# A change to a kernel

A Trainium2 kernel in raw Bass. Each change is traced through the code before it is run; then its result is given, and at the end why.

## The inputs

From the reference program:

~~~python
kernel_name = 'mk_gnn_preln_d2_gnn_r8_21e7b8'
~~~

The reference program's inputs, by name, type and shape:

~~~text
x: float32 [12500, 256]
src: int32 [200000]
dst: int32 [200000]
edge_weight: float32 [200000]
edge_weight1: float32 [200000, 1]
L0_gnn_weight: float32 [256, 256]
L1_gnn_Wq: float32 [256, 256]
L1_gnn_bq: float32 [256]
L1_gnn_Wk: float32 [256, 256]
L1_gnn_bk: float32 [256]
L1_gnn_Wv: float32 [256, 256]
L1_gnn_bv: float32 [256]
L1_gnn_Wo: float32 [256, 256]
L1_gnn_bo: float32 [256]
~~~

## The kernel

This version passes the check below. Parts that the changes do not touch are left out, as marked.

~~~python
from contextlib import ExitStack
import numpy as np
import concourse.bass as bass
from concourse import mybir
P = 128
N = 12500
E = 200000
D = 256
NH = 8
NB = 98
NLAST = N - (NB - 1) * P
T = 1563
J = T + NB - 1
JP = 13 * P
W = 8
NW = -(-J // W)
KVW = 256 + NH * 33
ROW = 257
BIG = 1.0e30
SCALE = float(np.float32(1.0) / np.sqrt(np.float32(32.0)))
F32 = mybir.dt.float32
I32 = mybir.dt.int32
BF16 = mybir.dt.bfloat16
ALU = mybir.AluOpType
ACT = mybir.ActivationFunctionType
AX = mybir.AxisListType
class Engine:
    def __init__(self, sem):
        self.sem = sem
        self.count = 0
        self.todo = []
        self.seen = {}
    def waits(self, tokens):
        for t in tokens:
            if t is None:
                continue
            sem, value = t
            if self.seen.get(id(sem), 0) < value:
                self.seen[id(sem)] = value
                self.todo.append(lambda e, sem=sem, value=value: e.wait_ge(sem, value))
    def op(self, fn, *tokens):
        self.waits(tokens)
        self.count += 1
        sem = self.sem
        self.todo.append(lambda e: fn(e).then_inc(sem, 1))
        return (sem, self.count)
    def do(self, fn, *tokens):
        self.waits(tokens)
        self.todo.append(fn)
class Slot:
    def __init__(self, sem):
        self.sem = sem
        self.count = 0
    def dma(self, eng, fn, *tokens):
        eng.waits(tokens)
        self.count += 16
        sem = self.sem
        eng.todo.append(lambda e: fn(e).then_inc(sem, 16))
        return (sem, self.count)
    @property
    def token(self):
        return (self.sem, self.count)
def build(nc, x, src, dst, edge_weight, weight, Wq, bq, Wk, bk, Wv, bv, Wo, bo, out, dump=None):
    def dram(name, shape, dt=F32):
        return nc.dram_tensor(name, shape, dt, kind="Internal").ap()
# ... lines 66 to 77 left out
    x1t = dram("x1t", (NB * P, D))
    with ExitStack() as top:
        top.enter_context(nc.allow_non_contiguous_dma(reason="vectors of one element per partition"))
        def mksem(name):
            return top.enter_context(nc.semaphore(name))
        def sb(stack, name, shape, dt=F32):
            return stack.enter_context(nc.sbuf_tensor(name, shape, dt))
        psum = [top.enter_context(nc.psum_tensor(f"ps{i}", [P, 512], F32)) for i in range(8)]
        iota = sb(top, "iota", [P, P])
        ident = sb(top, "ident", [P, P])
# ... lines 88 to 94 left out
        by_pool = ("fg", "cg", "kv", "ms", "sc")
        def phase(name, program, slots, kept=always):
            with ExitStack() as stack:
                eng = {k: Engine(mksem(f"{name}_{k}")) for k in ("pe", "dve", "act", "pool", "sp")}
                slot = {}
                used = [0, 0]
                for k, n in slots.items():
                    q = k in by_pool
                    while len(kept[q]) < used[q] + n:
                        kept[q].append(Slot(mksem(f"{name}_dma{int(q)}_{len(kept[q])}")))
                    slot[k] = kept[q][used[q]:used[q] + n]
                    used[q] += n
                program(stack, eng, slot)
                block = stack.enter_context(nc.Block())
                for key, deco in (("pe", block.tensor), ("dve", block.vector), ("act", block.scalar),
                                  ("pool", block.gpsimd), ("sp", block.sync)):
                    def run(e, todo=eng[key].todo):
                        for fn in todo:
                            fn(e)
                    deco(run)
        def four(kept, e, name):
            if "regs" not in kept:
                kept["regs"] = [e.alloc_register(f"{name}{i}") for i in range(4)]
            return kept["regs"]
        def bcast(ap, n):
            return ap.rearrange("p (a b) -> p a b", a=1).to_broadcast([P, n, ap.shape[-1]])
        def rows_of(ap, n=P):
            return ap.rearrange("p (j a) -> p j a", a=1).to_broadcast([P, ap.shape[-1], n])
        def pipeline(stages, n):
            for t in range(n + len(stages) - 1):
                for k in reversed(range(len(stages))):
                    if 0 <= t - k < n:
                        stages[k](t - k)
        def histogram(stack, en, keyT, ready, name, more=None):
            pe, dve = en["pe"], en["dve"]
            hot = sb(stack, f"hot{name}", [P, 3, W, P], BF16)
            C = sb(stack, f"C{name}", [P, JP])
# ... lines 132 to 163 left out
            return C, base, t_base, t_C
        def rank(en, hot, C, t, bank, *tokens):
            pe = en["pe"]
            pe.op(lambda e: e.matmul(psum[bank][:, 0:P], lhsT=trib[:, :], rhs=hot, start=True, stop=False), *tokens)
            return pe.op(lambda e: e.matmul(psum[bank][:, 0:P], lhsT=C[:, t:t + 1].to_broadcast([P, P]),
                                            rhs=ident[:, :], start=False, stop=True))
# ... lines 170 to 180 left out
            def one(t):
                o = dve.op(lambda e: e.tensor_scalar(hot[:, t % 4, :], iota[:, :], keyf[:, t:t + 1], None,
                                                     ALU.is_equal), free[t % 4], kf)
                held[t] = rank(en, hot[:, t % 4, :], C, t, t % 2, o, bank[t % 2], t_C)
            def two(t):
                nonlocal r
                r = bank[t % 2] = free[t % 4] = dve.op(lambda e: e.tensor_tensor_reduce(
                    scr[:, t % 2, :], hot[:, t % 4, :], psum[t % 2][:, 0:P], 1.0, 0.0, ALU.mult, ALU.add,
                    pos[:, t:t + 1]), held.pop(t))
# ... lines 190 to 226 left out
        def start(stack, en, sl):
# ... lines 228 to 257 left out
            dve.op(lambda e: e.tensor_copy(unsorted[:, :], psum[0][0:1, 0:1]), a)
            sp.waits([c.token for c in sl["cp"]])
        phase("start", start, {"cp": 3, "ld": 3})
        def sort_pass(k):
            def program(stack, en, sl):
# ... lines 263 to 301 left out
                if k == 1:
# ... lines 303 to 312 left out
                    done.append(l)
                sp.waits(done)
            return program
        with nc.If(nc.values_load(unsorted[0:1, 0:1], min_val=0, max_val=E) > 0):
            phase("sort0", sort_pass(0), {"ld": 1, "sc": 8}, unless_sorted)
            phase("sort1", sort_pass(1), {"ld": 1, "sc": 8}, unless_sorted)
        def prep(stack, en, sl):
# ... lines 320 to 340 left out
            def load_rows(slot, dst_ap, vec, *tok):
                slot.dma(sp, lambda e: e.dma_start(dst_ap(slice(0, P), slice(0, 12), P),
                                                   vec[0:full].rearrange("(c p e) -> p c e", p=P, e=P)), *tok)
                slot.dma(sp, lambda e: e.dma_start(dst_ap(slice(0, 26), 12, P),
                                                   vec[full:rest].rearrange("(p e) -> p e", e=P)))
                slot.dma(sp, lambda e: e.dma_start(dst_ap(slice(26, 27), 12, 64),
                                                   vec[rest:E].rearrange("(p e) -> p e", e=64)))
# ... lines 348 to 380 left out
            for q in (pe, dve, act, pool, sp):
                q.waits([dt, t_fields, prev[0], prev[1]])
            first.close()
            crow = sb(stack, "crow", [P, 13, P])
            def stats():
                free = [None] * 4
                last = None
                for b in range(NB):
                    a = dve.op(lambda e, b=b: e.bn_stats(stt[:, b % 4, :], h[:, b, :]), xl[b], free[b % 4])
                    last = free[b % 4] = dve.op(lambda e, b=b: e.bn_aggr(mv[:, b, :], stt[:, b % 4, :]), a)
                norm_all(dve, act, mv, sc, epst, last, t_eps)
                for b in range(NB):
                    act.op(lambda e, b=b: e.activation(h[:, b, :], h[:, b, :], ACT.Relu, bias=sc[:, 2, b:b + 1],
                                                       scale=sc[:, 1, b:b + 1]), (dve.sem, dve.count))
# ... lines 395 to 403 left out
            dt = gen2.dma(sp, lambda e: e.dma_start(starts.rearrange("(c p) e -> p c e", p=P), crow[:, :, :]),
                          prev[0], prev[1], t_fields)
            sp.waits([dt, gen.token])
        def norm_all(dve, act, mv, sc, epst, *tok):
            a = act.op(lambda e: e.activation(sc[:, 0, :], mv[:, :, 1], ACT.Sqrt, bias=epst[:, :], scale=1.0), *tok)
            a = dve.op(lambda e: e.reciprocal(sc[:, 1, :], sc[:, 0, :]), a)
            return dve.op(lambda e: e.scalar_tensor_tensor(out=sc[:, 2, :], in0=mv[:, :, 0], scalar=-1.0,
                                                           in1=sc[:, 1, :], op0=ALU.mult, op1=ALU.mult), a)
# ... lines 412 to 414 left out
        def l0a(stack, en, sl):
            pe, dve, act, pool, sp = (en[k] for k in ("pe", "dve", "act", "pool", "sp"))
            (gen,), (gen2,) = sl["gen"], sl["gen2"]
            NM = 3 * W
            NT = 20
# ... lines 420 to 431 left out
                fg = sb(pre, "fg", [P, 2, 5 * P])
# ... lines 433 to 465 left out
            for q in (pe, dve, act, pool, sp):
                q.waits([b3, b5, *psfree, *fgfree, g])
            Ob = sb(stack, "Ob0", [P, 2, W, P], BF16)
            Os = sb(stack, "Os0", [P, 2, W, P], BF16)
            OT = sb(stack, "OT0", [P, NT, P])
# ... lines 471 to 497 left out
            def onehots(w):
                n = min(W, J - w * W)
                j0 = w * W
                obtok[w] = dve.op(lambda e: e.tensor_tensor(
                    Ob[:, w % 2, 0:n, :], bcast(iotab[:, :], n), rows_of(dloc[:, j0:j0 + n]), ALU.is_equal),
                    otok.get((j0 - W) // 4 - 1))
                ostok[w] = dve.op(lambda e: e.tensor_tensor(
                    Os[:, w % 2, 0:n, :], bcast(iotab[:, :], n), rows_of(sdig[:, j0:j0 + n]), ALU.is_equal),
                    ranked.get(j0 - W - 1))
            def columns(j):
                if j >= J:
                    return
                psb = psum[0][:, :].bitcast(BF16)
                w = j // W
                for i in range(4):
                    t = pe.op(lambda e, i=i: e.transpose(psb[:, i * P:(i + 1) * P], Ob[:, w % 2, j % W + i, :],
                                                         identb[:, :]), obtok[w], bank[0])
                bank[0] = otok[j // 4] = act.op(lambda e: e.copy(
                    OT[:, j % NT:j % NT + 4, :], psb[:, 0:4 * P].rearrange("p (j n) -> p j n", n=P)), t,
                    hedone.get(j - NT + 3))
            def products(j):
                if j % 4 == 0:
                    m = min(4, J - j)
                    def ld(e):
                        r = four(vals, e, "l0a")
                        e.load(r[:m], brow[0:1, j:j + m])
                        vals["v"] = [e.snap(x, min_val=0, max_val=NB - 1) for x in r[:m]]
# ... lines 525 to 531 left out
                rktok[j] = rank(en, Os[:, j // W % 2, j % W, :], Cp, j, k2, ostok[j // W], bank[k2])
            def weigh(j):
                k = 1 + j % 3
                scaled[j] = bank[k] = act.op(lambda e: e.activation(mt[:, j % NM, 0:D], psum[k][:, 0:D], ACT.Copy,
                                                                    scale=wT[:, j:j + 1]),
                                             hetok.pop(j), mfree[j % NM])
                k2 = 4 + j % 3
                r = ranked[j] = bank[k2] = scrfree[j % 2] = dve.op(lambda e: e.tensor_tensor_reduce(
                    scr[:, j % 2, :], Os[:, j // W % 2, j % W, :], psum[k2][:, 0:P], 1.0, 0.0, ALU.mult, ALU.add,
                    pos[:, j // W % 2, j % W:j % W + 1]), rktok.pop(j), pos_free[j // W % 2], scrfree[j % 2])
                if j % W == W - 1 or j == J - 1:
                    w = j // W
                    n = j % W + 1
                    j0 = w * W
                    s0 = j0 % NM
                    c = dve.op(lambda e: e.tensor_copy(mt[:, s0:s0 + n, D], sT[:, j0:j0 + n]), *mfree[s0:s0 + n])
                    a = pos_free[w % 2] = dve.op(lambda e: e.tensor_tensor(
                        posI[:, w % 3, 0:n], pos[:, w % 2, 0:n], msk[:, j0:j0 + n], ALU.add), r, *mfree[s0:s0 + n])
                    for i in range(n):
                        mfree[s0 + i] = sl["ms"][s0 + i].dma(pool, lambda e, i=i: e.indirect_dma_start(
                            msgs, bass.IndirectOffsetOnAxis(ap=posI[:, w % 3, i:i + 1], axis=0),
                            mt[:, s0 + i, :], None, bounds_check=E - 1, oob_is_err=False), scaled[j0 + i], c, a)
# ... lines 554 to 556 left out
            def step(j):
                if j % W == 2 and j // W + 1 < NW:
                    onehots(j // W + 1)
                    columns(j + 6)
                if j % W == 5:
                    columns(j + 7)
                products(j)
            pipeline([step, lambda j: None, weigh], J)
            dt = finish_pairs()
            pool.waits(mfree)
            sp.waits([dt, t_z])
        phase("l0a", l0a, {"gen": 1, "gen2": 1, "fg": 2, "cg": 2, "ms": 3 * W})
        hstack.close()
        def l0b(stack, en, sl):
# ... lines 571 to 576 left out
            bias = sb(stack, "bias", [P, 3, D])
# ... lines 578 to 585 left out
            NM = 3 * W
# ... lines 587 to 590 left out
            O = sb(part, "O1", [P, 2, W, P])
# ... lines 592 to 614 left out
            S = {"acc": None}
            sp.waits([g])
            dve.waits([az, k])
            def load(w):
                for j in range(w * W, min(J, (w + 1) * W)):
                    if j % 4 == 0:
                        n = min(4, J - j)
                        def lds(e, j=j, n=n):
                            r = four(vs, e, "l0s")
                            e.load(r[:n], rows[0:1, 0, j:j + n])
                            vs["v"] = [e.snap(x, min_val=0, max_val=T - 1) for x in r[:n]]
                        sp.do(lds)
                    mtok[j] = sl["m"][j % NM].dma(sp, lambda e, j=j: e.dma_start(
                        mt[:, j % NM, :], msgs[bass.ds(vs["v"][j % 4] * P, P), :]), mfree[j % NM])
            def onehots(w):
                if w >= NW:
                    return
                j0 = w * W
                n = min(W, J - j0)
                s0 = j0 % NM
                a = dve.op(lambda e: e.tensor_tensor(sl8[:, w % 2, 0:n], mt[:, s0:s0 + n, D], bbc[:, j0:j0 + n],
                                                     ALU.subtract), *[mtok[j] for j in range(j0, j0 + n)])
                otok[w] = dve.op(lambda e: e.tensor_tensor(
                    O[:, w % 2, 0:n, :], bcast(iota[:, :], n), rows_of(sl8[:, w % 2, 0:n]), ALU.is_equal),
                    a, ofree[w % 2])
            def product(j):
                w = j // W
                for f in range(2):
                    m = pe.op(lambda e, f=f: e.matmul(
                        psum[j % 4][:, f * P:(f + 1) * P], lhsT=mt[:, j % NM, f * P:(f + 1) * P],
                        rhs=O[:, w % 2, j % W, :], start=True, stop=True), mtok[j], otok[w], bank[j % 4])
                ptok[j] = mfree[j % NM] = ofree[w % 2] = m
            def add(j):
                if j % 4 == 0:
                    n = min(4, J - j)
                    def ld(e):
                        r = four(vd, e, "l0d")
                        e.load(r[:n], rows[0:1, 1, j:j + n])
                        vd["v"] = [e.snap(x, min_val=0, max_val=NB - 1) for x in r[:n]]
                    dve.do(ld)
                def fn(e):
                    t = acc[:, bass.ds(vd["v"][j % 4], 1), :].rearrange("p a b -> p (a b)")
                    return e.tensor_tensor(t, t, psum[j % 4][:, 0:D], ALU.add)
                S["acc"] = bank[j % 4] = dve.op(fn, ptok.pop(j), S["acc"])
# ... lines 659 to 661 left out
            def step(j):
                if j % W == 0 and j // W + 2 < NW:
                    load(j // W + 2)
                if j % W == 4:
                    onehots(j // W + 1)
                product(j)
            pipeline([step, lambda j: None, add], J)
            last = S["acc"]
            for q in (pe, dve, act, pool, sp):
                q.waits([last, t_w, bt, *t_wt, *mfree])
            part.close()
            NX = 6
# ... lines 674 to 682 left out
            def x_load(b):
                s = b % NX
                n = P if b < NB - 1 else NLAST
                zz = dve.op(lambda e: e.memset(xt[:, s, :], 0.0), xfree[s]) if b == NB - 1 else None
                l[b] = sl["x"][s].dma(sp, lambda e: e.dma_start(xt[0:n, s, :], x[b * P:b * P + n, :]), xfree[s], zz, z)
            def x_product(b):
                for f in range(2):
                    m[b] = pe.op(lambda e, f=f: e.matmul(psum[b % 4][:, 0:D], lhsT=acc[:, b, f * P:(f + 1) * P],
                                                         rhs=wts[:, f, :], start=(f == 0), stop=(f == 1)), bank[b % 4])
            def x_add(b):
                a[b] = bank[b % 4] = xfree[b % NX] = dve.op(lambda e: e.tensor_tensor(
                    acc[:, b, :], xt[:, b % NX, :], psum[b % 4][:, 0:D], ALU.add), m[b], l[b])
            def x_stats(b):
                sfree[b % 4] = dve.op(lambda e: e.bn_stats(stt[:, b % 4, :], acc[:, b, :]), a[b], sfree[b % 4])
                sl["st"][b % 4].dma(sp, lambda e: e.dma_start(x1t[b * P:(b + 1) * P, :], acc[:, b, :]), a[b],
                                    sl["st"][b % 4].token)
            def x_aggr(b):
                sfree[b % 4] = dve.op(lambda e: e.bn_aggr(mv[:, b, :], stt[:, b % 4, :]), sfree[b % 4])
            pipeline([x_load, lambda b: None, lambda b: None, x_product, x_add, x_stats, x_aggr], NB)
            nrm = norm_all(dve, act, mv, sc, epst, *sfree, t_eps)
            NY = 3
# ... lines 704 to 713 left out
            def h_norm(b):
                s = b % NY
                hd[b] = act.op(lambda e: e.activation(ht[:, s, :], acc[:, b, :], ACT.Relu, bias=sc[:, 2, b:b + 1],
                                                      scale=sc[:, 1, b:b + 1]), nrm, hfree[s])
            def h_turn(b):
                k = b % 2
                for f in range(2):
                    tr[b] = pe.op(lambda e, f=f: e.transpose(psum[k][:, f * P:(f + 1) * P],
                                                             ht[:, b % NY, f * P:(f + 1) * P], ident[:, :]),
                                  hd[b], bank[k])
                hfree[b % NY] = tr[b]
                cp[b] = bank[k] = act.op(lambda e: e.copy(hT[:, b % NY, :], psum[k][:, 0:D]), tr[b], hTfree[b % NY])
            def h_products(b):
                k = 2 + b % 2
                for f in range(2):
                    qm[b] = pe.op(lambda e, f=f: e.matmul(psum[k][:, 0:D], lhsT=hT[:, b % NY, f * P:(f + 1) * P],
                                                          rhs=wt[:, f, 0, :], start=(f == 0), stop=(f == 1)),
                                  cp[b], bank[k])
                k2 = 4 + b % 3
                for f in range(2):
                    km[b] = pe.op(lambda e, f=f: e.matmul(
                        psum[k2][:, :], lhsT=hT[:, b % NY, f * P:(f + 1) * P],
                        rhs=wt[:, f, 1:3, :].rearrange("p a b -> p (a b)"), start=(f == 0), stop=(f == 1)), bank[k2])
                hTfree[b % NY] = km[b]
# ... lines 738 to 751 left out
            pipeline([h_norm, h_turn, h_products, h_out], NB)
            sp.waits(ofree + [q.token for q in sl["st"]])
        phase("l0b", l0b, {"gen": 1, "m": 3 * W, "w": 3, "x": 6, "st": 4, "qo": 3})
        def l1(stack, en, sl):
# ... lines 756 to 759 left out
            sI = sb(stack, "sI", [P, JP], I32)
            dloc = sb(stack, "dloc2", [P, JP], BF16)
            FT = sb(stack, "FT", [P, JP], BF16)
            LT = sb(stack, "LT", [P, JP], BF16)
            link = sb(stack, "link", [P, JP], BF16)
            link0 = sb(stack, "link0", [P, NW])
            NK = 20
            NQ = 4
            NOF = 12
            NT = 20
# ... lines 770 to 811 left out
            for q in (pe, dve, act, pool, sp):
                q.waits([r0, r1, r2, t1, t_pre, psfree[0], psfree[1], fgfree[0], fgfree[1]])
            kv = sb(stack, "kv", [P, NK, KVW], F32)
            qb = sb(stack, "qb", [P, NQ, D])
            Ob = sb(stack, "Ob", [P, 2, W, P], BF16)
            Of = sb(stack, "Of", [P, NOF, P])
            OT = sb(stack, "OT2", [P, NT, P])
            prod = sb(stack, "prod", [P, 2, D])
            sims = sb(stack, "sims", [P, 2, NH, W])
            FB = sb(stack, "FB", [P, NH, W])
            FS = sb(stack, "FS", [64, P])
            PM = sb(stack, "PM", [64, P])
            PL = sb(stack, "PL", [P, W, 9])
# ... lines 825 to 827 left out
            fw = sb(stack, "fw", [P, NH, W])
            ref = sb(stack, "ref", [P, NH, W])
            carry = sb(stack, "carry", [P, NH])
            alpha = sb(stack, "alpha", [P, 2, NH])
            dd = sb(stack, "dd", [P, NH, W])
            pp = sb(stack, "pp", [P, 2, NH, W])
            pv = sb(stack, "pv", [P, 2, NH * 33])
            t_carry = dve.op(lambda e: e.memset(carry[:, :], -BIG))
            t_d0 = act.op(lambda e: e.activation(D0[:, :, :, :].rearrange("p a b c -> p (a b c)"), iota[:, :],
                                                 ACT.Copy, scale=0.0, bias=-BIG))
            dve.waits([az])
            kvfree = [None] * NK
            ofree = [None] * NOF
            obfree = [None] * 2
            obtok, metok = {}, {}
            prodfree = [None] * 2
            qefree = [None] * 3
            ufree = [None] * 2
            qdone = {}
            kvtok, qtok, otok, qetok, simtok, simfree, oftok = {}, {}, {}, {}, {}, {}, {}
            vs, vp, vd = {}, {}, {}
            S = {"carry": t_carry, "d0": t_d0}
            def onehots(w):
                n = min(W, J - w * W)
                j0 = w * W
                obtok[w] = dve.op(lambda e: e.tensor_tensor(
                    Ob[:, w % 2, 0:n, :], bcast(iotab[:, :], n),
                    dloc[:, j0:j0 + n].rearrange("p (j a) -> p j a", a=1).to_broadcast([P, n, P]), ALU.is_equal),
                    obfree[w % 2])
            def columns(j):
                if j >= J:
                    return
                psb = psum[0][:, :].bitcast(BF16)
                w = j // W
                for i in range(4):
                    t = pe.op(lambda e, i=i: e.transpose(psb[:, i * P:(i + 1) * P], Ob[:, w % 2, j % W + i, :],
                                                         identb[:, :]), obtok[w], S.get("otp"))
                S["otp"] = otok[j // 4] = act.op(lambda e: e.copy(
                    OT[:, j % NT:j % NT + 4, :], psb[:, 0:4 * P].rearrange("p (j n) -> p j n", n=P)), t,
                    metok.get((j - NT) // W))
            def gather(j):
                if j < J:
                    kvtok[j] = sl["kv"][j % NK].dma(pool, lambda e: e.indirect_dma_start(
                        kv[:, j % NK, :], None, kvt, bass.IndirectOffsetOnAxis(ap=sI[:, j:j + 1], axis=0)),
                        kvfree[j % NK])
            def queries(j):
                if j >= J:
                    return
                if j % 4 == 0:
                    m = min(4, J - j)
                    def lds(e):
                        r = four(vs, e, "l1s")
                        e.load(r[:m], irow[0:1, j:j + m])
                        vs["b"] = [e.snap(x, min_val=0, max_val=NB - 1) for x in r[:m]]
                        r = four(vs.setdefault("B", {}), e, "l1t")
                        e.load(r[:m], irow[32:33, j:j + m])
                        vs["s"] = [e.snap(x, min_val=0, max_val=NQ - 1) for x in r[:m]]
                        r = four(vs.setdefault("C", {}), e, "l1u")
                        e.load(r[:m], irow[64:65, j:j + m])
                        vs["n"] = [e.snap(x, min_val=0, max_val=1) for x in r[:m]]
                    sp.do(lds)
                qtok[j] = sl["q"][j % NQ].dma(sp, lambda e: e.dma_start(
                    qb[:, bass.ds(vs["s"][j % 4], 1), :].rearrange("p a d -> p (a d)"),
                    qt[bass.ds(vs["b"][j % 4] * P, P), :], cond=vs["n"][j % 4],
                    bounds_check="skip_entire_dma"), qdone.get(j - NQ))
            def expand(j):
                if j >= J:
                    return
                if j % 4 == 0:
                    m = min(4, J - j)
                    def ldp(e):
                        r = four(vp, e, "l1p")
                        e.load(r[:m], irow[32:33, j:j + m])
                        vp["s"] = [e.snap(x, min_val=0, max_val=NQ - 1) for x in r[:m]]
                    pe.do(ldp)
                qetok[j] = qdone[j] = pe.op(lambda e: e.matmul(
                    psum[1 + j % 3][:, 0:D], lhsT=OT[:, j % NT, :],
                    rhs=qb[:, bass.ds(vp["s"][j % 4], 1), :].rearrange("p a d -> p (a d)"), start=True, stop=True),
                    otok[j // 4], qtok[j], qefree[j % 3])
            def scores(w):
                n = min(W, J - w * W)
                for i in range(n):
                    j = w * W + i
                    gather(j + 4)
                    queries(j + 3)
                    if i == 2 and w + 1 < NW:
                        onehots(w + 1)
                        columns(j + 6)
                    if i == 5:
                        columns(j + 7)
                    expand(j + 2)
                    pr = dve.op(lambda e, j=j: e.tensor_tensor(
                        prod[:, j % 2, :], psum[1 + j % 3][:, 0:D],
                        kv[:, j % NK, 0:D], ALU.mult), qetok.pop(j), kvtok[j], prodfree[j % 2])
                    qefree[j % 3] = pr
                    yield
                    r = prodfree[j % 2] = dve.op(lambda e, j=j, w=w, i=i: e.tensor_reduce(
                        sims[:, w % 2, :, i], prod[:, j % 2, :].rearrange("p (h d) -> p h d", h=NH), AX.X,
                        ALU.add), pr, simfree.get(w - 2))
                    if n < W and i == n - 1:
                        r = dve.op(lambda e, w=w, n=n: e.memset(sims[:, w % 2, :, n:W], 0.0), r)
                    simtok[w] = r
                    yield
            def softmax(w):
                n = min(W, J - w * W)
                j0 = w * W
                fb = act.op(lambda e: e.copy(FB[:, :, :], bcast(FT[:, j0:j0 + W], NH)), S.get("tf"))
                d1 = act.op(lambda e: e.copy(D0[:, 0, :, 1:W], bcast(link[:, j0 + 1:j0 + W], NH)), S.get("scan"),
                            S["d0"])
                d2 = act.op(lambda e: e.copy(D0[:, 1, :, 0:W - 1], bcast(link[:, j0 + 1:j0 + W], NH)))
                tf = S["tf"] = pe.op(lambda e: e.transpose(psum[4][0:64, P:2 * P],
                                                           FB[:, :, :].rearrange("p a b -> p (a b)"), ident[:, :]),
                                     fb, S.get("b4"))
                for k in range(0, n, 4):
                    m = min(4, n - k)
                    for i in range(k, k + m):
                        act.waits([ofree[(j0 + i) % NOF]])
                        oftok[j0 + i] = None
                    o = act.op(lambda e, k=k, m=m: e.copy(Of[:, (j0 + k) % NOF:(j0 + k) % NOF + m, :],
# ... lines 947 to 957 left out
                tb = S["tb"] = pe.op(lambda e: e.transpose(psum[4][:, 2 * P:2 * P + 64], PM[:, :],
                                                           ident[0:64, 0:64]), pm)
                l2 = act.op(lambda e: e.copy(PL[:, :, NH], LT[:, j0:j0 + W]), S.get("m9"))
                yield
                pl = S["b4"] = dve.op(lambda e: e.tensor_tensor(
                    PL[:, :, 0:NH].rearrange("p j h -> p h j"),
                    psum[4][:, 2 * P:2 * P + 64].rearrange("p (h j) -> p h j", h=NH),
                    bcast(LT[:, j0:j0 + W], NH), ALU.mult), tb, S.get("m9"))
                for i in range(n):
                    m9 = pe.op(lambda e, i=i: e.matmul(psum[5][:, i * 9:(i + 1) * 9], lhsT=Of[:, (j0 + i) % NOF, :],
                                                       rhs=PL[:, i, :], start=True, stop=True),
                               pl, l2, oftok[j0 + i], S.get("d"))
                S["m9"] = m9
                yield
                yield
                v9 = psum[5][:, 0:W * 9].rearrange("p (j k) -> p j k", k=9)
                ab = dve.op(lambda e: e.tensor_scalar(absent[:, 0:n], v9[:, 0:n, NH], BIG, -BIG, ALU.mult, ALU.add),
                            m9)
                if n < W:
                    ab = dve.op(lambda e: e.memset(val[:, :, :], 0.0), ab)
                yield
                v = dve.op(lambda e: e.tensor_tensor(
                    val[:, :, 0:n], v9[:, 0:n, 0:NH].rearrange("p j h -> p h j"), bcast(absent[:, 0:n], NH),
                    ALU.add), ab, S.get("scan"))
                S["val"] = v
                yield
                v = dve.op(lambda e: e.scalar_tensor_tensor(
                    out=val[:, :, 0], in0=carry[:, :], scalar=link0[:, w:w + 1], in1=val[:, :, 0], op0=ALU.add,
                    op1=ALU.max), v, S["carry"])
                yield
                f = dve.op(lambda e: e.tensor_tensor_scan(
                    fw[:, :, :].rearrange("p a b -> p (a b)"), D0[:, 0, :, :].rearrange("p a b -> p (a b)"),
                    val[:, :, :].rearrange("p a b -> p (a b)"), 0.0, ALU.add, ALU.max), v, d1)
                yield
                r = S["scan"] = dve.op(lambda e: e.tensor_tensor_scan(
                    ref[:, :, :].rearrange("p a b -> p (a b)")[:, ::-1],
                    D0[:, 1, :, :].rearrange("p a b -> p (a b)")[:, ::-1],
                    fw[:, :, :].rearrange("p a b -> p (a b)")[:, ::-1], 0.0, ALU.add, ALU.max), f, d2, S.get("me"))
                for i in range(n):
                    me = pe.op(lambda e, i=i: e.matmul(psum[5][:, 128 + i * NH:128 + (i + 1) * NH],
                                                       lhsT=OT[:, (j0 + i) % NT, :], rhs=ref[:, :, i], start=True,
                                                       stop=True), r, S.get("d"))
                metok[w] = S["me"] = me
                yield
                al = dve.op(lambda e: e.scalar_tensor_tensor(
                    out=alpha[:, 0, :], in0=carry[:, :], scalar=link0[:, w:w + 1], in1=ref[:, :, 0], op0=ALU.add,
                    op1=ALU.subtract), r, S.get("ex"))
                ex = S["ex"] = act.op(lambda e: e.activation(alpha[:, 1, :], alpha[:, 0, :], ACT.Exp, scale=SCALE),
                                      al, S.get("resc"))
                S["carry"] = dve.op(lambda e: e.tensor_copy(carry[:, :], ref[:, :, n - 1]), al)
                yield
                d = S["d"] = simfree[w] = dve.op(lambda e: e.tensor_tensor(
                    dd[:, :, 0:n], sims[:, w % 2, :, 0:n],
                    psum[5][:, 128:128 + n * NH].rearrange("p (j h) -> p h j", h=NH), ALU.subtract), me,
                    S.get("pp"))
                S["pp"] = act.op(lambda e: e.activation(pp[:, w % 2, :, 0:n], dd[:, :, 0:n], ACT.Exp, scale=SCALE),
                                 d, S.get(f"ppf{w % 2}"))
                yield
                def rescale(e):
                    r = four(vd, e, "l1d")
                    e.load(r[:1], irow[0:1, j0:j0 + 1])
                    b = e.snap(r[0], min_val=0, max_val=NB - 1)
                    t = acc[:, bass.ds(b, 1), :, :].rearrange("p a h d -> p (a h) d")
                    return e.tensor_tensor(t, t, alpha[:, 1, :].rearrange("p (h a) -> p h a", a=1)
                                           .to_broadcast([P, NH, 33]), ALU.mult)
                S["acc"] = S["resc"] = dve.op(rescale, ex, S.get("acc"))
                yield
            def sums(w):
                n = min(W, J - w * W)
                utok = {}
                def weigh(i):
                    j = w * W + i
                    p = kvfree[j % NK] = dve.op(lambda e: e.tensor_tensor(
                        pv[:, j % 2, :].rearrange("p (h d) -> p h d", h=NH),
                        kv[:, j % NK, D:KVW].rearrange("p (h d) -> p h d", h=NH),
                        pp[:, w % 2, :, i:i + 1].to_broadcast([P, NH, 33]), ALU.mult),
                        S["pp"], S.get(f"pv{j % 2}"), kvtok.pop(j))
                    utok[i] = S[f"pv{j % 2}"] = ofree[j % NOF] = pe.op(lambda e: e.matmul(
                        psum[6 + j % 2][:, 0:NH * 33], lhsT=Of[:, j % NOF, :], rhs=pv[:, j % 2, :], start=True,
                        stop=True), p, ufree[j % 2])
                    S[f"ppf{w % 2}"] = p
                def add(i):
                    j = w * W + i
                    if i % 4 == 0:
                        m = min(4, n - i)
                        def ld(e):
                            r = four(vd, e, "l1d")
                            e.load(r[:m], irow[0:1, j:j + m])
                            vd["v"] = [e.snap(x, min_val=0, max_val=NB - 1) for x in r[:m]]
                        dve.do(ld)
                    def fn(e):
                        t = acc[:, bass.ds(vd["v"][i % 4], 1), :, :].rearrange("p a h d -> p (a h d)")
                        return e.tensor_tensor(t, t, psum[6 + j % 2][:, 0:NH * 33], ALU.add)
                    S["acc"] = ufree[j % 2] = dve.op(fn, utok.pop(i), S["acc"])
                weigh(0)
                yield
                for i in range(1, n):
                    weigh(i)
                    yield
                    add(i - 1)
                    yield
                add(n - 1)
                yield
            for j in range(4):
                gather(j)
            for j in range(3):
                queries(j)
            onehots(0)
            columns(0)
# ... lines 1067 to 1069 left out
            for w in range(NW + 1):
# ... lines 1071 to 1073 left out
                turns = 0
                live = True
                while live:
                    live = next(one, 1) is None
                    if next(two, 1) is None:
                        live = True
                    else:
                        for _ in range(4):
                            live = (next(three, 1) is None) or live
                    turns += 1
            S_acc = S["acc"]
            w = sl["w"]
            wraw = kv[:, 0:1, 0:2 * D].rearrange("p a (b d) -> p (a b) d", b=2)
            wot = kv[:, 1:2, 0:2 * D].rearrange("p a (b d) -> p (a b) d", b=2)
            bias = kv[:, 2, 0:D]
            l = w[0].dma(sp, lambda e: e.dma_start(wraw, Wo.rearrange("(a p) d -> p a d", p=P)), *kvfree)
            bt = w[1].dma(sp, lambda e: e.dma_start(
                bias, bo.rearrange("(a d) -> a d", a=1).to_broadcast([P, D])))
            c = None
            for a in range(2):
                for b in range(2):
                    t = pe.op(lambda e, a=a, b=b: e.transpose(psum[0][:, 0:P], wraw[:, a, b * P:(b + 1) * P],
                                                              ident[:, :]), l, c, S["otp"])
                    c = act.op(lambda e, a=a, b=b: e.copy(wot[:, b, a * P:(a + 1) * P], psum[0][:, 0:P]), t,
                               *kvfree)
            t_wo = c
            rs = sb(stack, "rs", [P, 2, NH])
            ofr = [None] * 2
            xf = [None] * 2
            p1 = p2 = None
            dve.waits([S_acc])
            for b in range(NB):
                s = b % 2
                n = P if b < NB - 1 else NLAST
                ot = kv[:, 4 + s, 0:D]
                oT = kv[:, 6 + s, 0:D]
                xt = kv[:, 8 + s, 0:D]
                l = sl["x"][s].dma(sp, lambda e, b=b, xt=xt: e.dma_start(xt, x1t[b * P:(b + 1) * P, :]), xf[s])
                a = dve.op(lambda e, b=b, s=s: e.tensor_scalar(rs[:, s, :], acc[:, b, :, 32], 1e-30, None, ALU.max))
                a = dve.op(lambda e, s=s: e.reciprocal(rs[:, s, :], rs[:, s, :]), a)
                a = dve.op(lambda e, b=b, s=s, ot=ot: e.tensor_tensor(
                    ot.rearrange("p (h d) -> p h d", h=NH), acc[:, b, :, 0:32],
                    rs[:, s, :].rearrange("p (h a) -> p h a", a=1).to_broadcast([P, NH, 32]), ALU.mult),
                    a, ofr[s], *kvfree)
                for f in range(2):
                    t = pe.op(lambda e, f=f, ot=ot, s=s: e.transpose(psum[1][:, f * P:(f + 1) * P],
                                                                     ot[:, f * P:(f + 1) * P], ident[:, :]),
                              a, p1)
                ofr[s] = t
                p1 = act.op(lambda e, oT=oT: e.copy(oT, psum[1][:, 0:D]), t, *kvfree)
                for f in range(2):
                    m = pe.op(lambda e, f=f, oT=oT: e.matmul(psum[2][:, 0:D], lhsT=oT[:, f * P:(f + 1) * P],
                                                             rhs=wot[:, f, :], start=(f == 0), stop=(f == 1)),
                              p1, t_wo, p2, *qefree)
                a = dve.op(lambda e, xt=xt: e.tensor_tensor(xt, xt, bias, ALU.add), l, bt)
                a = p2 = dve.op(lambda e, xt=xt: e.tensor_tensor(xt, xt, psum[2][:, 0:D], ALU.add), a, m)
                xf[s] = sl["o"][s].dma(sp, lambda e, b=b, n=n, xt=xt: e.dma_start(out[b * P:b * P + n, :],
                                                                                  xt[0:n, :]), a)
            sp.waits(xf)
        phase("l1", l1, {"gen": 1, "fg": 2, "kv": 20, "q": 4, "w": 2, "x": 2, "o": 2})
_INS = ["x", "src", "dst", "edge_weight", "L0_gnn_weight", "L1_gnn_Wq", "L1_gnn_bq", "L1_gnn_Wk", "L1_gnn_bk",
        "L1_gnn_Wv", "L1_gnn_bv", "L1_gnn_Wo", "L1_gnn_bo"]
def kernel(**inputs):
    import numpy as _np
    import concourse.bacc as _bacc
    from concourse import mybir as _mybir
    from concourse.bass_utils import run_bass_kernel_spmd as _run
    nc = _bacc.Bacc("TRN2", target_bir_lowering=False, num_devices=1)
    arrays, args = {}, []
    for name in _INS:
        a = _np.ascontiguousarray(inputs[name])
        arrays[f"in_{name}"] = a
        args.append(nc.dram_tensor(f"in_{name}", a.shape, _mybir.dt.from_np(a.dtype), kind="ExternalInput").ap())
    out = nc.dram_tensor("out_0", (N, D), F32, kind="ExternalOutput").ap()
    build(nc, *args, out)
    r = _run(nc, [arrays], core_ids=[0])
    return r.results[0]["out_0"]
~~~

## The check

Each version is built for the chip and then run in the instruction-level simulator with its race detector on. The run must end, and the outputs must be finite and agree with the reference within bounds. A version can fail by a data race, a semaphore race, a deadlock, NaN or inf, wrong values, a read of memory that it has not written, or a refusal by the build. The simulator fills memory that was never written with NaN and refuses most reads of bytes that still belong to an earlier tile. The race detector takes semaphore waits and drains, with what follows from them, as order. Queue order serves between TensorE's matmuls and transposes, except in the row-tile case below; on another engine it does not order a compute instruction's write after an earlier compute instruction's read, whatever the distance. It also counts as data races, when nothing orders them, two engines on one PSUM bank and 32-partition quadrant, reads included; two matmuls from different row tiles of one tiling mode into one bank and quadrant; and two Pool instructions in which different Q7 cores both read or both write the same 16 partitions, the cores being counted from each operand's start partition. A wait on an engine's compute instruction covers its earlier compute instructions. Most reads of SBUF or PSUM bytes last written under another tensor's name are refused, padding included.

## Change 1, to the kernel above

~~~diff
--- before.py
+++ after.py
@@ -831,7 +831,7 @@
             alpha = sb(stack, "alpha", [P, 2, NH])
             dd = sb(stack, "dd", [P, NH, W])
             pp = sb(stack, "pp", [P, 2, NH, W])
-            pv = sb(stack, "pv", [P, 2, NH * 33])
+            pv = sb(stack, "pv", [P, 3, NH * 33])
             t_carry = dve.op(lambda e: e.memset(carry[:, :], -BIG))
             t_d0 = act.op(lambda e: e.activation(D0[:, :, :, :].rearrange("p a b c -> p (a b c)"), iota[:, :],
                                                  ACT.Copy, scale=0.0, bias=-BIG))
@@ -841,8 +841,9 @@
             obfree = [None] * 2
             obtok, metok = {}, {}
             prodfree = [None] * 2
-            qefree = [None] * 3
-            ufree = [None] * 2
+            qefree = [None] * 2
+            UB = (3, 6, 7)
+            ufree = [None] * 3
             qdone = {}
             kvtok, qtok, otok, qetok, simtok, simfree, oftok = {}, {}, {}, {}, {}, {}, {}
             vs, vp, vd = {}, {}, {}
@@ -901,9 +902,9 @@
                         vp["s"] = [e.snap(x, min_val=0, max_val=NQ - 1) for x in r[:m]]
                     pe.do(ldp)
                 qetok[j] = qdone[j] = pe.op(lambda e: e.matmul(
-                    psum[1 + j % 3][:, 0:D], lhsT=OT[:, j % NT, :],
+                    psum[1 + j % 2][:, 0:D], lhsT=OT[:, j % NT, :],
                     rhs=qb[:, bass.ds(vp["s"][j % 4], 1), :].rearrange("p a d -> p (a d)"), start=True, stop=True),
-                    otok[j // 4], qtok[j], qefree[j % 3])
+                    otok[j // 4], qtok[j], qefree[j % 2])
             def scores(w):
                 n = min(W, J - w * W)
                 for i in range(n):
@@ -917,9 +918,9 @@
                         columns(j + 7)
                     expand(j + 2)
                     pr = dve.op(lambda e, j=j: e.tensor_tensor(
-                        prod[:, j % 2, :], psum[1 + j % 3][:, 0:D],
+                        prod[:, j % 2, :], psum[1 + j % 2][:, 0:D],
                         kv[:, j % NK, 0:D], ALU.mult), qetok.pop(j), kvtok[j], prodfree[j % 2])
-                    qefree[j % 3] = pr
+                    qefree[j % 2] = pr
                     yield
                     r = prodfree[j % 2] = dve.op(lambda e, j=j, w=w, i=i: e.tensor_reduce(
                         sims[:, w % 2, :, i], prod[:, j % 2, :].rearrange("p (h d) -> p h d", h=NH), AX.X,
@@ -975,20 +976,16 @@
                             m9)
                 if n < W:
                     ab = dve.op(lambda e: e.memset(val[:, :, :], 0.0), ab)
-                yield
                 v = dve.op(lambda e: e.tensor_tensor(
                     val[:, :, 0:n], v9[:, 0:n, 0:NH].rearrange("p j h -> p h j"), bcast(absent[:, 0:n], NH),
                     ALU.add), ab, S.get("scan"))
                 S["val"] = v
-                yield
                 v = dve.op(lambda e: e.scalar_tensor_tensor(
                     out=val[:, :, 0], in0=carry[:, :], scalar=link0[:, w:w + 1], in1=val[:, :, 0], op0=ALU.add,
                     op1=ALU.max), v, S["carry"])
-                yield
                 f = dve.op(lambda e: e.tensor_tensor_scan(
                     fw[:, :, :].rearrange("p a b -> p (a b)"), D0[:, 0, :, :].rearrange("p a b -> p (a b)"),
                     val[:, :, :].rearrange("p a b -> p (a b)"), 0.0, ALU.add, ALU.max), v, d1)
-                yield
                 r = S["scan"] = dve.op(lambda e: e.tensor_tensor_scan(
                     ref[:, :, :].rearrange("p a b -> p (a b)")[:, ::-1],
                     D0[:, 1, :, :].rearrange("p a b -> p (a b)")[:, ::-1],
@@ -1013,6 +1010,7 @@
                 S["pp"] = act.op(lambda e: e.activation(pp[:, w % 2, :, 0:n], dd[:, :, 0:n], ACT.Exp, scale=SCALE),
                                  d, S.get(f"ppf{w % 2}"))
                 yield
+                yield
                 def rescale(e):
                     r = four(vd, e, "l1d")
                     e.load(r[:1], irow[0:1, j0:j0 + 1])
@@ -1028,13 +1026,13 @@
                 def weigh(i):
                     j = w * W + i
                     p = kvfree[j % NK] = dve.op(lambda e: e.tensor_tensor(
-                        pv[:, j % 2, :].rearrange("p (h d) -> p h d", h=NH),
+                        pv[:, j % 3, :].rearrange("p (h d) -> p h d", h=NH),
                         kv[:, j % NK, D:KVW].rearrange("p (h d) -> p h d", h=NH),
                         pp[:, w % 2, :, i:i + 1].to_broadcast([P, NH, 33]), ALU.mult),
-                        S["pp"], S.get(f"pv{j % 2}"), kvtok.pop(j))
-                    utok[i] = S[f"pv{j % 2}"] = ofree[j % NOF] = pe.op(lambda e: e.matmul(
-                        psum[6 + j % 2][:, 0:NH * 33], lhsT=Of[:, j % NOF, :], rhs=pv[:, j % 2, :], start=True,
-                        stop=True), p, ufree[j % 2])
+                        S["pp"], S.get(f"pv{j % 3}"), kvtok.pop(j))
+                    utok[i] = S[f"pv{j % 3}"] = ofree[j % NOF] = pe.op(lambda e: e.matmul(
+                        psum[UB[j % 3]][:, 0:NH * 33], lhsT=Of[:, j % NOF, :], rhs=pv[:, j % 3, :], start=True,
+                        stop=True), p, ufree[j % 3])
                     S[f"ppf{w % 2}"] = p
                 def add(i):
                     j = w * W + i
@@ -1047,17 +1045,15 @@
                         dve.do(ld)
                     def fn(e):
                         t = acc[:, bass.ds(vd["v"][i % 4], 1), :, :].rearrange("p a h d -> p (a h d)")
-                        return e.tensor_tensor(t, t, psum[6 + j % 2][:, 0:NH * 33], ALU.add)
-                    S["acc"] = ufree[j % 2] = dve.op(fn, utok.pop(i), S["acc"])
-                weigh(0)
-                yield
-                for i in range(1, n):
-                    weigh(i)
-                    yield
-                    add(i - 1)
-                    yield
-                add(n - 1)
-                yield
+                        return e.tensor_tensor(t, t, psum[UB[j % 3]][:, 0:NH * 33], ALU.add)
+                    S["acc"] = ufree[j % 3] = dve.op(fn, utok.pop(i), S["acc"])
+                for i in range(n + 2):
+                    if i < n:
+                        weigh(i)
+                        yield
+                    if i >= 2:
+                        add(i - 2)
+                        yield
             for j in range(4):
                 gather(j)
             for j in range(3):
@@ -1078,7 +1074,7 @@
                     if next(two, 1) is None:
                         live = True
                     else:
-                        for _ in range(4):
+                        for _ in range(2):
                             live = (next(three, 1) is None) or live
                     turns += 1
             S_acc = S["acc"]
@@ -1097,40 +1093,46 @@
                     c = act.op(lambda e, a=a, b=b: e.copy(wot[:, b, a * P:(a + 1) * P], psum[0][:, 0:P]), t,
                                *kvfree)
             t_wo = c
-            rs = sb(stack, "rs", [P, 2, NH])
-            ofr = [None] * 2
-            xf = [None] * 2
-            p1 = p2 = None
-            dve.waits([S_acc])
-            for b in range(NB):
-                s = b % 2
+            rs = sI[:, 0:NB * NH].bitcast(F32).rearrange("p (b h) -> p b h", h=NH)
+            a = dve.op(lambda e: e.tensor_scalar(rs, acc[:, :, :, 32], 1e-30, None, ALU.max), S_acc)
+            t_rs = dve.op(lambda e: e.reciprocal(rs, rs), a)
+            for q in (dve, act, sp):
+                q.waits(kvfree)
+            pe.waits(qefree)
+            bank = {k: None for k in range(1, 8)}
+            otfr, oTfr, xf = [None] * 3, [None] * 3, [None] * 6
+            l, a, t, c, m, a2 = ({} for _ in range(6))
+            ot = lambda b: kv[:, 3 + b % 3, 0:D]
+            oT = lambda b: kv[:, 6 + b % 3, 0:D]
+            xt = lambda b: kv[:, 9 + b % 6, 0:D]
+            def o_load(b):
+                l[b] = sl["x"][b % 6].dma(sp, lambda e: e.dma_start(xt(b), x1t[b * P:(b + 1) * P, :]), xf[b % 6])
+            def o_scale(b):
+                a[b] = dve.op(lambda e: e.tensor_tensor(
+                    ot(b).rearrange("p (h d) -> p h d", h=NH), acc[:, b, :, 0:32],
+                    rs[:, b, :].rearrange("p (h a) -> p h a", a=1).to_broadcast([P, NH, 32]), ALU.mult),
+                    t_rs, otfr[b % 3])
+            def o_turn(b):
+                k = 1 + b % 2
+                for f in range(2):
+                    t[b] = otfr[b % 3] = pe.op(lambda e, f=f: e.transpose(
+                        psum[k][:, f * P:(f + 1) * P], ot(b)[:, f * P:(f + 1) * P], ident[:, :]), a[b], bank[k])
+                c[b] = bank[k] = act.op(lambda e: e.copy(oT(b), psum[k][:, 0:D]), t[b], oTfr[b % 3])
+            def o_product(b):
+                k = UB[b % 3]
+                for f in range(2):
+                    m[b] = oTfr[b % 3] = pe.op(lambda e, f=f: e.matmul(
+                        psum[k][:, 0:D], lhsT=oT(b)[:, f * P:(f + 1) * P], rhs=wot[:, f, :], start=(f == 0),
+                        stop=(f == 1)), c[b], t_wo, bank[k])
+                a2[b] = dve.op(lambda e: e.tensor_tensor(xt(b), xt(b), bias, ALU.add), l[b], bt)
+            def o_out(b):
+                k = UB[b % 3]
                 n = P if b < NB - 1 else NLAST
-                ot = kv[:, 4 + s, 0:D]
-                oT = kv[:, 6 + s, 0:D]
-                xt = kv[:, 8 + s, 0:D]
-                l = sl["x"][s].dma(sp, lambda e, b=b, xt=xt: e.dma_start(xt, x1t[b * P:(b + 1) * P, :]), xf[s])
-                a = dve.op(lambda e, b=b, s=s: e.tensor_scalar(rs[:, s, :], acc[:, b, :, 32], 1e-30, None, ALU.max))
-                a = dve.op(lambda e, s=s: e.reciprocal(rs[:, s, :], rs[:, s, :]), a)
-                a = dve.op(lambda e, b=b, s=s, ot=ot: e.tensor_tensor(
-                    ot.rearrange("p (h d) -> p h d", h=NH), acc[:, b, :, 0:32],
-                    rs[:, s, :].rearrange("p (h a) -> p h a", a=1).to_broadcast([P, NH, 32]), ALU.mult),
-                    a, ofr[s], *kvfree)
-                for f in range(2):
-                    t = pe.op(lambda e, f=f, ot=ot, s=s: e.transpose(psum[1][:, f * P:(f + 1) * P],
-                                                                     ot[:, f * P:(f + 1) * P], ident[:, :]),
-                              a, p1)
-                ofr[s] = t
-                p1 = act.op(lambda e, oT=oT: e.copy(oT, psum[1][:, 0:D]), t, *kvfree)
-                for f in range(2):
-                    m = pe.op(lambda e, f=f, oT=oT: e.matmul(psum[2][:, 0:D], lhsT=oT[:, f * P:(f + 1) * P],
-                                                             rhs=wot[:, f, :], start=(f == 0), stop=(f == 1)),
-                              p1, t_wo, p2, *qefree)
-                a = dve.op(lambda e, xt=xt: e.tensor_tensor(xt, xt, bias, ALU.add), l, bt)
-                a = p2 = dve.op(lambda e, xt=xt: e.tensor_tensor(xt, xt, psum[2][:, 0:D], ALU.add), a, m)
-                xf[s] = sl["o"][s].dma(sp, lambda e, b=b, n=n, xt=xt: e.dma_start(out[b * P:b * P + n, :],
-                                                                                  xt[0:n, :]), a)
+                z = bank[k] = dve.op(lambda e: e.tensor_tensor(xt(b), xt(b), psum[k][:, 0:D], ALU.add), a2[b], m[b])
+                xf[b % 6] = sl["o"][b % 6].dma(sp, lambda e: e.dma_start(out[b * P:b * P + n, :], xt(b)[0:n, :]), z)
+            pipeline([o_load, lambda b: None, o_scale, o_turn, o_product, o_out], NB)
             sp.waits(xf)
-        phase("l1", l1, {"gen": 1, "fg": 2, "kv": 20, "q": 4, "w": 2, "x": 2, "o": 2})
+        phase("l1", l1, {"gen": 1, "fg": 2, "kv": 20, "q": 4, "w": 2, "x": 6, "o": 6})
 _INS = ["x", "src", "dst", "edge_weight", "L0_gnn_weight", "L1_gnn_Wq", "L1_gnn_bq", "L1_gnn_Wk", "L1_gnn_bk",
         "L1_gnn_Wv", "L1_gnn_bv", "L1_gnn_Wo", "L1_gnn_bo"]
 def kernel(**inputs):
~~~

### Trace

1. Hunks in order.
- `pv` goes from 2 to 3 slots per partition (1056 bytes more).
- `qefree` shrinks to 2; `UB = (3, 6, 7)` appears; `ufree` grows to 3.
- `expand` moves from bank `1 + j % 3` to bank `1 + j % 2` and waits `qefree[j % 2]`.
- `scores` reads bank `1 + j % 2` and sets `qefree[j % 2]`.
- `softmax` loses four `yield`s before the reverse scan and gains one before `rescale`.
- `weigh` and `add` use `pv` slot `j % 3` and bank `UB[j % 3]`; the loop of `sums` now runs `n + 2` trips, `add` two behind `weigh`.
- `three` advances 2 times per turn instead of 4.
- The tail becomes a six-stage pipeline over `NB` = 98 blocks, with `rs` laid over `sI`, banks 1, 2, 3, 6, 7 and `kv` slots 3 to 14; the slots `x` and `o` become 6 each.

2. `pv` size. Three slots of 264 fp32 are 3168 bytes against 2112. Growth is about 1 KiB, partly offset by the removed `rs` (64 bytes). Some tiles of the phase are unlisted, so the total cannot be formed.

3. `expand` and `scores`. The order within one trip of `scores` for column j is: `gather(j + 4)`, `queries(j + 3)`, possibly `onehots` and `columns`, then `expand(j + 2)`, and only afterwards `pr = dve.op(... psum[1 + j % 2] ...)` followed by `qefree[j % 2] = pr`. So `expand` runs two columns ahead of the read.

Old banks, j = 10: `expand(12)` writes bank 1 + 12 % 3 = 1 and waits `qefree[0]`, set by the product of column 9. Column 10 sits in bank 2 and column 11 in bank 3. Three live columns had three banks.

New banks, j = 10: `expand(12)` writes bank 1 + 12 % 2 = 1. Column 10 was written by `expand(10)` into bank 1 + 10 % 2 = 1, the same bank, the same columns `0:D`, all partitions. The product of column 10 is not yet appended to the DVE list when `expand(12)` is built. Its wait is `qefree[0]`, whose last value is the product of column 8. Question: does any other wait put the product of column 10 before `expand(12)`?

4. The other waits of `expand(12)` are `otok[3]` and `qtok[12]`. `otok[3]` is an ACT copy of `OT`, which depends on `obtok` (a DVE one-hot issued earlier), on `S["otp"]` and on `metok` of an older window. `qtok[12]` is a DMA that waits `qdone.get(8)`, a matmul. Every token used at that point was created before the product of column 10 was appended, since `Engine.op` returns the counter value at creation. A DVE token of smaller count cannot imply a later DVE instruction. PE entries queued earlier carry only earlier tokens as well. Hence nothing makes PE wait for the product of column 10 before `expand(12)`.

5. In the reverse direction, the product of column 10 waits `qetok.pop(10)`, which is `expand(10)`, then `kvtok[10]` and `prodfree[0]`. None is `expand(12)`. `kvtok[10]` is a gather that waits an older `kvfree`. So DVE may read bank 1 before, during or after the matmul of column 12 writes it. The pair is unordered in both directions.

6. First trips. The start calls of `expand` fall among the left-out lines; `scores` itself settles it. At j = 0, `expand(2)` writes bank 1 with `qefree[0]` still `None`, and the product of column 0 also reads bank 1 as 1 + 0 % 2. At j = 1, `expand(3)` writes bank 2 while the product of column 1 reads bank 2. So the overlap occurs from the first trip. At the last trips `expand` returns for j >= J = 1660, and only the final two columns escape it.

7. What the overlap does. The Trainium skill's PSUM page says two engines on one bank and quadrant at once collide and that a semaphore must guard by bank. Here a TensorE write and a VectorE read hit the same bank and the same bytes. With `start=True` the matmul of column 12 also replaces the queries of column 10, so the scores may use wrong data. The data race is met whichever engine happens to be faster, since no order exists.

8. Banks of `sums`. Column i issues `weigh(i)` with `ufree[j % 3]`, the `add` of column j − 3, which was appended one trip earlier (trip i − 1 runs `add(i - 3)`). Trip 0 has only `weigh(0)`, trip 2 has `weigh(2)` and `add(0)`, and trip n + 1 runs `add(n - 1)`. Across windows, all adds of the earlier window end before the next generator begins in the printed loop structure, so `ufree` is current. Bank 3 is no longer written by `expand`. `pv` slot reuse waits the matmul through `S["pv..."]`. This closes.

9. `softmax` yields. The removed ones keep every token: `ab`, `S.get("scan")`, `v`, `S["carry"]`, `d1`, `f`, `d2`, `S.get("me")`. Only emission order among DVE instructions shifts. The extra `yield` before `rescale` leaves its `ex` and `S.get("acc")` waits.

10. Tail. `sI` has 1664 int32 per partition, and 98 × 8 = 784 are used, a whole-word bitcast. `rs` is written by DVE after `S_acc`; the gathers that read `sI` finished before the products that wait `kvtok`, which precede `S_acc` on DVE. The write is under the same tensor `sI`. `o_product` for block b waits `bank[k]`, set by `o_out(b - 3)`; `pipeline` appends that output two trips before. `o_turn` waits `bank[1 + b % 2]`, the copy of block b − 2. `kv` slots 3 to 5, 6 to 8 and 9 to 14 are disjoint from 0 to 2, and each engine first waits `kvfree`. `xt` reuse waits the store through `xf`. PE waits `qefree`, covering earlier DVE reads of banks 1 and 2. Slots: 1 + 4 + 2 + 6 + 6 = 19 non-pool, below the 41 of `l0b`.

11. Weighing. The only fault found is certain: `expand(j + 2)` rewrites the bank that the product of column j still has to read, with its wait pointing at column j − 2. Wrong values could follow, but the unordered PSUM access comes first and exists on every schedule. No waiting cycle arises, as `expand` waits too little rather than too much. The forecast is a data race on PSUM banks 1 and 2 in `l1`.

Verdict before the run: it fails with a data race (chance of passing: 3 in 100).

### Result

The version failed with a data race.

~~~text
PsumBankConflict: PSUM bank conflict (core 0): DVE READ(ps1) and the earlier PE WRITE(ps1) both use PSUM bank 1, partitions 0-31, and nothing orders them: the earlier instruction is PE instruction #12462 and engine DVE is only synchronized with PE instructions through #12460.
Prior Instruction I-133833 :  PE Matmult out=[dt.float32@ps1_set:[[512, 128], [1, 256]]] in=[dt.float32@qb_set:R[PE_tmp_133831][[1024, 128], [1, 256]], dt.float32@OT2_set+256:[[2560, 128], [1, 128]]] start_tensor_calc=True stop_tensor_calc=True tile_size=(128, 128) tile_position=(0, 0)  update:S[l1_pe]++1
Current Instruction I-161840 : DVE TensorTensor wait:S[l0a_dma1_2]>=128 out=[dt.float32@prod_set:[[512, 128], [1, 256]]] in=[dt.float32@ps1_set:[[512, 128], [1, 256]], dt.float32@kv_set:[[10400, 128], [1, 256]]] op=AluOpType.mult  update:S[l1_dve]++1
~~~

## Trying a fix

Step 3 already found this fault. The message shows its missing order: the DVE TensorTensor reading ps1 is synchronized through PE #12460, while Matmult #12462 has written bank 1. A repair that keeps two banks must append column j's product and set qefree[j % 2] before expand(j + 2) collects its wait; moving the call suffices.

~~~diff
--- before.py
+++ after.py
@@ -917,9 +917,9 @@
                     if i == 5:
                         columns(j + 7)
-                    expand(j + 2)
                     pr = dve.op(lambda e, j=j: e.tensor_tensor(
                         prod[:, j % 2, :], psum[1 + j % 2][:, 0:D],
                         kv[:, j % NK, 0:D], ALU.mult), qetok.pop(j), kvtok[j], prodfree[j % 2])
                     qefree[j % 2] = pr
+                    expand(j + 2)
                     yield
                     r = prodfree[j % 2] = dve.op(lambda e, j=j, w=w, i=i: e.tensor_reduce(
~~~

expand(j + 2) now waits for the product that reads its bank, and that product waits for expand(j), so both directions are ordered. Every token still exists before its wait is built, so no waiting cycle appears. No space or semaphore is added. The left-out start calls likely cover columns 0 and 1. The remaining risk is a second fault in the rotated banks of sums, the left-out loop lines, or the tail with rs over sI; the traced waits close there. Chance of passing: 88 in 100.

The patched version passed the check.

The pass confirms the call's new place: `expand(j + 2)` now takes its wait from column j's product, so the patch cures the fault, and was not run on a chip. With two banks this order is needed; what it gives up is the freedom of that matmul to run before the product. The two-bank and three-bank rotations stay. The try guessed, as it says, at the start calls. No run tested the other hunks alone.

## Why change 1 failed

The deciding rule is in the check and on the Trainium skill's PSUM page: two engines on one bank and quadrant need an order. That page reports collisions and wrong reads on trn2, and `start=True` could overwrite unread queries, so a run on a chip could go wrong too (none was made). Before the change, `1 + j % 3` and `qefree[j % 3]` gave columns j, j + 1 and j + 2 a bank each.

The trace in hindsight. Steps 3 to 5 decided it.

Four details are false. Step 4 says that `otok[3]` depends on "`metok` of an older window"; for `columns(12)` the lookup is `metok.get((12 - 20) // 8)`, key -1, which is `None`. Step 5 says `kvtok[10]` is "a gather that waits an older `kvfree`"; with `NK = 20`, `kvfree[10]` is still `None` when `gather(10)` is built. Step 10 says "each engine first waits `kvfree`"; the code has `for q in (dve, act, sp)`, while PE waits `qefree`. Step 9 says "Only emission order among DVE instructions shifts"; the PE and ACT entries that `softmax` appends after the removed yields can also shift against those of a generator advanced beside it. None of these changes the fault.

Step 6 leaves the first calls of `expand` to left-out lines, and rightly does not need them. The pass of the patched version also agrees with the conclusions of steps 8 to 10 on `sums`, the softmax yields and the tail, in the simulator. No second fault showed.

To carry over. When a change shrinks a PSUM rotation, compare the number of banks with how many columns ahead the producer is issued. Check that the free token it waits on has already been set by the last read of what the bank now holds, not by an earlier read of the same bank, or that another wait orders that last read first.
